# A change to a kernel

A Trainium2 kernel in raw Bass. Each change is traced through the code before it is run; then its result is given, and at the end why.

## The inputs

The reference program's inputs, by name, type and shape:

~~~text
x: float32 [8, 128, 512]
ctx_4096: float32 [8, 128, 512]
mask_BxSxS2_ff1: float32 [8, 128, 128]
L0_attn_Wq: float32 [512, 512]
L0_attn_bq: float32 [512]
L0_attn_Wk: float32 [512, 512]
L0_attn_bk: float32 [512]
L0_attn_Wv: float32 [512, 512]
L0_attn_bv: float32 [512]
L0_attn_Wo: float32 [512, 512]
L0_attn_bo: float32 [512]
L0_xattn_wq: float32 [512, 4096]
L0_xattn_wk: float32 [512, 1024]
L0_xattn_wv: float32 [512, 1024]
L0_xattn_wo: float32 [4096, 512]
L0_ffn_gate_qweight: int32 [64, 1376]
L0_ffn_gate_scales: float16 [4, 1376]
L0_ffn_gate_zeros: int32 [4, 172]
L0_ffn_up_qweight: int32 [64, 1376]
L0_ffn_up_scales: float16 [4, 1376]
L0_ffn_up_zeros: int32 [4, 172]
L0_ffn_down_qweight: int32 [172, 512]
L0_ffn_down_scales: float16 [11, 512]
L0_ffn_down_zeros: int32 [11, 64]
~~~

## The kernel

This version passes the check below. Parts that the changes do not touch are left out, as marked.

~~~python
from contextlib import ExitStack
import numpy as np
import concourse.bass as bass
from concourse import mybir
ALU = mybir.AluOpType
ACT = mybir.ActivationFunctionType
AX_X = mybir.AxisListType.X
F32 = mybir.dt.float32
F16 = mybir.dt.float16
BF16 = mybir.dt.bfloat16
I32 = mybir.dt.int32
U16 = mybir.dt.uint16
P = 128
NB, S, D = 8, 128, 512
# ... lines 15 to 18 left out
BH = HALF // S
# ... lines 20 to 22 left out
G, QH, DK = 8, 4, 128
INTER, GS, PACK = 1376, 128, 8
NI = -(-INTER // P)
# ... lines 26 to 32 left out
E_P = 8
# ... lines 34 to 37 left out
BLOCKS = NK * NHALF
TILES1 = 2 * BH
STEPS1 = BLOCKS * TILES1
FIRST = -TILES1 - 4
PAIRED = (0, 1), (G - 2, G - 1)
ORDER = ([(0, 0), (1, 0), (0, 1), (1, 1)] + [(g, h) for g in range(2, G - 2) for h in range(NHALF)]
         + [(G - 2, 0), (G - 1, 0), (G - 2, 1), (G - 1, 1)])
T0 = STEPS1 + 8
IDLE = 16
STEPS = len(ORDER) * BH
END = T0 + STEPS
def fill_plan():
# ... lines 50 to 52 left out
    plan += [(STEPS1 - 3 + h, "q", (0, h)) for h in range(QH)]
    plan += [(STEPS1 + 1, "k", (1,)), (STEPS1 + 2, "v", (1,))]
    plan += [(STEPS1 + 3, "q", (1, 0)), (STEPS1 + 4, "q", (1, 1)), (STEPS1 + 5, "q", (1, 2))]
    plan += [(STEPS1 + 6, "o", (4,)), (STEPS1 + 7, "o", (5,)), (STEPS1 + 7, "o", (6,))]
    plan += [(T0, "o", (7,)), (T0, "t", (0, 4))]
    plan += [(T0 + 1, "q", (1, 3)), (T0 + 1, "t", (0, 5)), (T0 + 1, "t", (0, 6)), (T0 + 2, "t", (0, 7))]
    for block in range(2, len(ORDER)):
        s = T0 + BH * (block - 1) - 1
        plan += [(s, "q", (block, 0)), (s, "k", (block,)), (s + 1, "q", (block, 1)), (s + 2, "q", (block, 2)),
                 (s + 3, "q", (block, 3)), (s + 3, "v", (block,))]
    plan += [(END - 5 + b, "t", (1, b)) for b in range(4)]
    plan.sort(key=lambda fill: fill[0])
    return plan
FILLS = fill_plan()
NF = len(FILLS)
ROPES = [f for f, (_, kind, _) in enumerate(FILLS) if kind in "qk"]
# ... lines 69 to 71 left out
def quiet(t):
    return all(FILLS[f][1] == "t" for f in fills_at(t))
def find_fill(kind, *what):
    return FILLS.index(next(f for f in FILLS if f[1] == kind and f[2] == what))
def ropes_before(f):
    return sum(1 for r in ROPES if r < f)
def first_fill(g):
    return min(f for f, (_, kind, what) in enumerate(FILLS) if kind in "kvq" and ORDER[what[0]][0] == g)
def last_fill(g):
    return max(f for f, (_, kind, what) in enumerate(FILLS) if kind in "kvq" and ORDER[what[0]][0] == g)
def last_merge(g):
    return BH * BLOCK_OF[(g, NHALF - 1)] + BH - 1
def weight_plan():
    qkv = {0: [39, 41, 42, 43, 44, 45], 1: [54, 55, 57, 58, 60, 61]}
    out = {0: [50, 52, 55, 58], 1: [T0 + 2, T0 + 3, T0 + 4, T0 + 5]}
    for g in range(2, G):
        s, room = FILLS[last_fill(g - 2)][0] + 1, FILLS[first_fill(g)][0] - FILLS[last_fill(g - 2)][0] - 1
        qkv[g] = [s + p for p in range(6)] if room >= 6 else [s, s, s + 1, s + 1, s + 2, s + 2]
        s = T0 + last_merge(g - 2) + 4
        out[g] = [s + h for h in range(QH)]
    return qkv, out
QKV_SLOT, OUT_SLOT = weight_plan()
W1_SLOT = {(3, 0): 7, (3, 1): 9, (3, 2): 10}
X_SLOT = {0: 5, 1: 7, 2: 10, 3: 12}
CTX_SLOT = {(1, 0): 9, (1, 1): 11, (1, 2): 15, (1, 3): 17, (0, 0): 25, (0, 1): 27, (0, 2): 31, (0, 3): 33}
# ... lines 97 to 103 stand in the diff
GATE_UP = ([(i, 0) for i in range(4)] + [(i, 1) for i in range(4)]
           + [(i, h) for i in range(4, NI) for h in range(NHALF)])
GU_POS = {ih: n for n, ih in enumerate(GATE_UP)}
# ... lines 107 to 112 stand in the diff
                   fq, fs, fz, stack_d, tables_d, ident_d, tri_d, cosq_d, sinq_d, cosk_d, sink_d, shq_d, shz_d, out):
    with ExitStack() as ctx:
        def sem(name):
            return ctx.enter_context(nc.semaphore(name))
        def sb(name, shape, dt, stack=ctx):
            return stack.enter_context(nc.sbuf_tensor(name, shape, dt))
        bank = [ctx.enter_context(nc.psum_tensor(f"bank{i}", [P, 512], F32)) for i in range(8)]
        res = sb("res", [P, NB, D], F32)
# ... lines 121 to 128 stand in the diff
        identb = sb("identb", [P, P], BF16)
        tri = sb("tri", [P, P], BF16)
        mbias = sb("mbias", [P, NB, S], BF16)
        bcol = sb("bcol", [P, 3, NK], F32)
        bcols = sb("bcols", [P, 3, NK], F32)
        cosq = sb("cosq", [P, S], F32)
        sinq = sb("sinq", [P, S], F32)
        cosk = sb("cosk", [P, S], F32)
        sink = sb("sink", [P, S], F32)
        shq = sb("shq", [P, 1], U16)
        shz = sb("shz", [P, PACK], I32)
        rden1 = sb("rden1", [P, 2, HC], F32)
        den2 = sb("den2", [P, 2, QH], F32)
        rden2 = sb("rden2", [P, 2, QH], F32)
        lnst = sb("lnst", [P, 2, 6], F32)
        lnmv = sb("lnmv", [P, 3, 2], F32)
        lnve, lnrs = sb("lnve", [P, 3, 1], F32), sb("lnrs", [P, 3, 1], F32)
        power = sb("power", [P, 1], F32)
        def at(kb, name, shape, dt):
            with ExitStack() as place:
                if kb:
                    sb(f"under_{name}", [P, int(kb * 512)], F16, place)
                return sb(name, shape, dt, place)
        qstk = at(0, "qstk", [P, 2, 4, HALF], F16)
        kstk = at(8, "kstk", [P, 2, 2, 4, HALF], F16)
        q1h, q1l = at(24, "q1h", [P, HALF], F16), at(25, "q1l", [P, HALF], F16)
        k1h, k1l = at(26, "k1h", [P, HALF], F16), at(27, "k1l", [P, HALF], F16)
        v1h = at(28, "v1h", [P, 2, BH, HC, HD1 + 1], F16)
        v1l = at(30.25, "v1l", [P, 2, BH, HC, HD1], F16)
        onrm = at(32.25, "onrm", [P, 2, P], F32)
        oTh, oTl = at(33.5, "oTh", [P, NK, T], F16), at(41.5, "oTl", [P, NK, T], F16)
        woTh, woTl = at(49.5, "woTh", [P, NK, D], F16), at(53.5, "woTl", [P, NK, D], F16)
        xs = [at(57.5, "xs0", [P, NK, HALF], F32), at(65.5, "xs1", [P, NK, HALF], F32)]
        w1s = [at(73.5, "w1s0", [P, 3, NK, P], F32), at(65.5, "w1s1", [P, 3, NK, P], F32)]
        w1h = [at(kb, f"w1h{c}", [P, 3, NK, P], F16) for c, kb in enumerate((79.5, 85.5, 155.5, 119.5))]
        w1l = [at(kb, f"w1l{c}", [P, 3, NK, P], F16) for c, kb in enumerate((82.5, 88.5, 158.5, 127.5))]
        qkf = at(91.5, "qkf", [P, 2, HALF], F32)
        woTs = at(95.5, "woTs", [P, NK, D], F32)
        mask_f = at(103.5, "mask_f", [P, NB, S], F32)
        bo_bc = at(107.5, "bo_bc", [P, D], F32)
        tri_f = at(109.5, "tri_f", [P, P], F32)
        tz, ts = at(110, "tz", [NR, D // PACK], I32), at(110.25, "ts", [NR, D], F16)
        znb = at(111.25, "znb", [NR, D], I32)
        z1, sw = at(113.25, "z1", [NR, D], F16), at(114.25, "sw", [NR, D], F16)
        cTh, cTl = at(139.5, "cTh", [P, NK, T], F16), at(147.5, "cTl", [P, NK, T], F16)
        xqs = at(57.5, "xqs", [P, NK, QH * DK], F32)
        xks, xvs = at(65.5, "xks", [P, NK, DK], F32), at(67.5, "xvs", [P, NK, DK], F32)
        xqh, xql = at(115.5, "xqh", [P, 2, NK, QH * DK], F16), at(123.5, "xql", [P, 2, NK, QH * DK], F16)
        xkh, xkl = at(131.5, "xkh", [P, 2, NK, DK], F16), at(133.5, "xkl", [P, 2, NK, DK], F16)
        xvh, xvl = at(135.5, "xvh", [P, 2, NK, DK], F16), at(137.5, "xvl", [P, 2, NK, DK], F16)
        rcos, rsin = at(79.5, "rcos", [P, 2, HALF], F32), at(83.5, "rsin", [P, 2, HALF], F32)
        rot = at(87.5, "rot", [P, 2, HALF], F32)
        q2h, q2l = at(0, "q2h", [P, 2, QH, HALF], F16), at(8, "q2l", [P, 2, QH, HALF], F16)
        k2h, k2l = at(91.5, "k2h", [P, 2, HALF], F16), at(93.5, "k2l", [P, 2, HALF], F16)
# ... lines 183 to 189 stand in the diff
        nib = at(42, "nib", [P, 3 * D], U16)
        dif = at(45, "dif", [P, 2, 3 * D], F16)
        deq = at(51, "deq", [P, 2, 3 * D], F32)
        wg_at = (63, 155.5, 99.5, 103.5)
        wgh = [at(kb, f"wgh{i}", [P, 2, D], F16) for i, kb in enumerate(wg_at)]
        wgl = [at(kb + 2, f"wgl{i}", [P, 2, D], F16) for i, kb in enumerate(wg_at)]
        wd_at = (67, 77.5, 159.5, 87.5, 89.5, 91.5, 93.5, 95.5, 97.5, 107.5, 109.5)
        wdh = [at(kb, f"wdh{i}", [P, D], F16) for i, kb in enumerate(wd_at)]
        wdl = [at(kb + 1, f"wdl{i}", [P, D], F16) for i, kb in enumerate(wd_at)]
        in_at = (115.5, 119.5, 123.5, 127.5, 131.5, 135.5, 139.5, 143.5, 147.5, 151.5, 0)
        inh = [at(kb, f"inh{i}", [P, T], F16) for i, kb in enumerate(in_at)]
        inl = [at(kb + 2, f"inl{i}", [P, T], F16) for i, kb in enumerate(in_at)]
        sig, gated = at(79.5, "sig", [P, 2, HALF], F32), at(83.5, "gated", [P, 2, HALF], F32)
        yh = at(4, "yh", [P, 2, D], F16)
        early_in, table_in, res_in, wo1_in, codes_tab_in = (
            sem("early_in"), sem("table_in"), sem("res_in"), sem("wo1_in"), sem("codes_tab_in"))
        w1_in, ctx_in, x_in = sem("w1_in"), [sem("ctx_in0"), sem("ctx_in1")], [sem(f"x_in{k}") for k in range(NK)]
        x_late, w1_first, bias_in = sem("x_late"), [sem(f"w1_first{i}") for i in range(6)], sem("bias_in")
        first_hi, first_lo, idle_zero, idle_done = sem("first_hi"), sem("first_lo"), sem("idle_zero"), sem("idle_done")
        xT_hi, xT_lo, cT_hi, cT_lo = sem("xT_hi"), sem("xT_lo"), sem("cT_hi"), sem("cT_lo")
        consts_ready, mask_ready, res_ready, zeroed, power_set = (
            sem("consts_ready"), sem("mask_ready"), sem("res_ready"), sem("zeroed"), sem("power_set"))
        scaled_bias, wo1_hi, wo1_ready = sem("scaled_bias"), sem("wo1_hi"), sem("wo1_ready")
        w1_hi, w1_lo = sem("w1_hi"), sem("w1_lo")
        piece_scaled, piece_hi = sem("piece_scaled"), sem("piece_hi")
        k1_psum, q1_psum, v1_psum = sem("k1_psum"), sem("q1_psum"), sem("v1_psum")
        k1_f32, q1_f32, v1_hi, v1_lo = sem("k1_f32"), sem("q1_f32"), sem("v1_hi"), sem("v1_lo")
        qk_hi, qk_lo = sem("qk_hi"), sem("qk_lo")
        k1_out, q1_out, stack_in = sem("k1_out"), sem("q1_out"), [sem("stack_in0"), sem("stack_in1")]
        s_psum, nmax_done, ebias_done, exp_done = sem("s_psum"), sem("nmax_done"), sem("ebias_done"), sem("exp_done")
        t_psum, pT_hi, pT_lo = sem("t_psum"), sem("pT_hi"), sem("pT_lo")
        pv_done, rden_done, onrm_done, oT_psum = sem("pv_done"), sem("rden_done"), sem("onrm_done"), sem("oT_psum")
        oT_hi, oT_lo = sem("oT_hi"), sem("oT_lo")
        ln_sum, ln_stat, ln_aggr, ln_ve, ln_rs, ln_out = (
            sem("ln_sum"), sem("ln_stat"), sem("ln_aggr"), sem("ln_ve"), sem("ln_rs"), sem("ln_out"))
        xt_hi, late_psum, late_hi, late_lo = sem("xt_hi"), sem("late_psum"), sem("late_hi"), sem("late_lo")
        xq_in, xkv_in, xo_in = sem("xq_in"), sem("xkv_in"), sem("xo_in")
        xq_hi, xq_lo, xo_hi, xo_lo = sem("xq_hi"), sem("xq_lo"), sem("xo_hi"), sem("xo_lo")
        fill_psum, fill_free, rope_rot, rope_hi, rope_lo = (
# ... lines 229 to 235 stand in the diff
            sem("f_nib"), sem("f_dif"), sem("f_deq"), sem("f_whi"), sem("f_wlo"), sem("f_dlo"))
        f_gate, f_up, f_sig, f_gated, f_inter, f_ihi, f_ilo = (
            sem("f_gate"), sem("f_up"), sem("f_sig"), sem("f_gated"), sem("f_inter"), sem("f_ihi"), sem("f_ilo"))
        f_y, f_y16, out_done = sem("f_y"), sem("f_y16"), sem("out_done")
        def split_products(pe, out_ap, ah, al, bh, bl, first, last):
            pe.matmul(out_ap, ah, bh, start=first, stop=False)
            pe.matmul(out_ap, ah, bl, start=False, stop=False)
            return pe.matmul(out_ap, al, bh, start=False, stop=last)
        def rope_out(f):
            _, kind, what = FILLS[f]
            if kind == "k":
# ... lines 247 to 253 left out
        def proj_bank(j, which):
            return bank[(3 * j + "kqv".index(which)) % 2]
        def turn_bank(u):
            return bank[4 + 3 * (u % 2)]
# ... lines 258 to 261 left out
        def _(sp):
# ... lines 263 to 276 left out
            def bring_keys(j):
# ... lines 278 to 280 left out
                for slot, part in enumerate((0, 1, 0)):
                    for side in range(2):
                        rows = slice(slot * ROWS + side * HD1, slot * ROWS + (side + 1) * HD1)
                        sp.dma_start(kstk[rows, j % 2, side, :, :],
                                     stack_d[j % 2, part].rearrange("(p s d) t -> s d p t", s=2, d=HD1)[side]
                                     ).then_inc(stack_in[j % 2], 16)
            def stack_rows(j):
# ... lines 288 to 290 left out
                    sp.wait_ge(s_psum, TILES1 * (j - 1))
                bring_keys(j)
                sp.wait_ge(q1_out, 32 * (j + 1))
# ... lines 294 to 305 stand in the diff
                    sp.dma_start(dst[:, :, :], w.rearrange("(k p) n -> p k n", p=P)[:, :, g * DK:(g + 1) * DK]).then_inc(xkv_in, 16)
            def load_o(g):
                if g == 0:
                    sp.wait_ge(wo1_ready, NK)
                    sp.wait_ge(mask_ready, 1)
                    sp.wait_ge(res_ready, NB)
# ... lines 312 to 317 stand in the diff
                if i >= 2:
                    sp.wait_ge(f_deq, i - 1)
                sp.dma_start(qst[:, i % 2, :].rearrange("p (m n) -> p m n", m=3),
                             fq[i].rearrange("m p n -> p m n")).then_inc(codes_in[i % 2], 16)
                sp.dma_start(tst[:, i % 2, :, :],
                             tables_d[:, 3 * i:3 * i + 3, :].rearrange("t m n -> t (m n)").partition_broadcast(P)).then_inc(codes_in[i % 2], 16)
# ... lines 324 to 336 left out
            for dst, src in ((ident, ident_d), (tri_f, tri_d)):
# ... lines 338 to 358 left out
            stack_rows(3)
            sp.dma_start(woTs[:, :, :], woT.rearrange("(k p) n -> p k n", p=P)).then_inc(wo1_in, 16)
            sp.wait_ge(tab_ready, 2)
# ... lines 362 to 381 stand in the diff
                sp.dma_start(out[b], res[:, b, :]).then_inc(out_done, 16)
# ... lines 383 to 389 stand in the diff
            nc.gpsimd.tensor_copy(identb[:, :], ident[:, :]).then_inc(consts_ready, 1)
            nc.gpsimd.tensor_copy(tri[:, :], tri_f[:, :]).then_inc(consts_ready, 1)
# ... lines 392 to 430 left out
            def pieces(t):
                for (c, i), slot in W1_SLOT.items():
                    if slot == t:
                        w1_piece(c, i)
                for g in POOL_QKV:
                    for piece in range(6):
                        if QKV_SLOT[g][piece] == t:
                            qkv_piece(g, piece)
                for g in POOL_OUT:
                    for h in range(QH):
                        if OUT_SLOT[g][h] == t:
# ... lines 442 to 448 left out
            def rotated_lo(f):
                r = ropes_before(f)
                hi, lo = rope_out(f)
                pool.wait_ge(rope_hi, r + 1)
# ... lines 453 to 461 stand in the diff
            def scale_codes(i):
                pool.wait_ge(f_dif, i + 1)
# ... lines 464 to 474 left out
            def inverse_sds(layer, t):
                for (norm, b), slot in APPLY_SLOT.items():
                    if norm == layer and slot == t + 1:
                        inverse_sd(layer * NB + b)
            for t in range(FIRST, END + 7):
                j, n, v = t // TILES1, t % TILES1, t - T0
# ... lines 481 to 491 left out
                if 0 <= v < STEPS:
# ... lines 493 to 496 left out
                for i in CODES_SLOT:
                    if CODES_SLOT[i] == t:
                        scale_codes(i)
                inverse_sds(0, t)
            for i in range(len(CODES_SLOT), NI):
# ... lines 502 to 505 left out
        def _(act):
            def split_hi(dst, src, e):
                return nc.scalar.activation(dst, src, ACT.Copy, scale=2.0 ** e)
            def w1_split_hi(c, i):
# ... lines 510 to 513 left out
                split_hi(w1h[c][:, i, :, :], w1s[c % 2][:, i, :, :], E_W).then_inc(w1_hi, 1)
# ... lines 515 to 535 left out
            def v1_out(j):
                act.wait_ge(v1_psum, j + 1)
                if j >= 2:
                    act.wait_ge(pv_done, TILES1 * (j - 1))
# ... lines 540 to 542 left out
            def exps1(u):
# ... lines 544 to 546 left out
                split_hi(ebias[:, u % 2, :], nmax[:, u % 2, :], -2 * E_QK - 2).then_inc(ebias_done, 1)
# ... lines 548 to 550 left out
                for j in range(4):
                    last = nc.scalar.activation(prob[:, u % 2, j * S:(j + 1) * S],
                                                bank[2 + u % 2][:, j * S:(j + 1) * S], ACT.Exp,
                                                bias=ebias[:, u % 2, j:j + 1], scale=2.0 ** (-2 * E_QK) / 4)
                last.then_inc(exp_done, 1)
            def p1_hi(u):
                act.wait_ge(t_psum, u + 1)
                if u >= 2:
# ... lines 559 to 565 stand in the diff
                if piece == 4:
                    act.wait_ge(xkv_in, 32 * (g + 1))
                if g == 1:
# ... lines 569 to 573 left out
                split_hi(dst, src, E_W).then_inc(xq_hi, 1)
            def o_weight_hi(g, h):
# ... lines 576 to 579 left out
                split_hi(xoh[:, g % 2, h, :], xos[:, h, :], E_W).then_inc(xo_hi, 1)
            def rotated_hi(f):
                r, n = ropes_before(f), FILLS[f][2][0]
                hi, _ = rope_out(f)
# ... lines 584 to 587 left out
            def values_hi(f):
                n = FILLS[f][2][0]
                act.wait_ge(fill_psum, f + 1)
                if n >= 2:
                    act.wait_ge(c_pv, BH * (n - 1))
                split_hi(v2h[:, n % 2, :, :], bank[f % 2][:, :].rearrange("p (b d) -> p b d", b=BH),
                         E_V2 - E_X - E_W).then_inc(v2_hi, 1)
            def turned_hi(f):
                b = FILLS[f][2][1]
                act.wait_ge(fill_psum, f + 1)
                split_hi(aTh[:, :, b * S:(b + 1) * S], by_k(bank[f % 2][:, :]), E_X).then_inc(xt_hi, 1)
            def late_turned_hi(b):
                act.wait_ge(late_psum, b - BH + 1)
                split_hi(aTh[:, :, b * S:(b + 1) * S], by_k(bank[4 + b % 2][:, :]), E_X).then_inc(late_hi, 1)
            def weight_pieces(t):
                for g in range(len(POOL_QKV), G):
                    for piece in range(6):
                        if QKV_SLOT[g][piece] == t:
                            qkv_hi(g, piece)
                for g in range(len(POOL_OUT), G):
                    for h in range(QH):
# ... lines 609 to 620 left out
            def x_split_hi(half, k):
                act.wait_ge(x_in[k] if half == 0 else x_late, 16)
                split_hi(aTh[:, k, half * HALF:(half + 1) * HALF], xs[0][:, k, :], E_X).then_inc(xT_hi, 1)
# ... lines 624 to 627 left out
            def bring_first_queries():
                act.wait_ge(q1_out, 32)
                for slot, part in enumerate((2, 2, 3)):
                    act.dma_start(qstk[slot * ROWS:(slot + 1) * ROWS, 0, :, :],
                                  stack_d[0, part].rearrange("(p r) t -> r p t", r=ROWS)).then_inc(stack_in[0], 16)
# ... lines 633 to 640 left out
            for i, e in enumerate((E_QK, E_QK, E_V1)):
                split_hi(bcols[:, i, :], bcol[:, i, :], e).then_inc(scaled_bias, 1)
            w1_split_hi(0, 2)
            for t in range(FIRST, T0):
                j, n = t // TILES1, t % TILES1
                rotations(t)
                if 0 <= t < STEPS1:
                    exps1(t)
                if 1 <= t <= STEPS1:
# ... lines 650 to 665 left out
                for k, slot in X_SLOT.items():
                    if slot == t:
                        x_split_hi(1, k)
                weight_pieces(t)
                bank_splits(t)
            def exps(v):
# ... lines 672 to 678 stand in the diff
                    last = nc.scalar.activation(prob[:, v % 2, j * S:(j + 1) * S],
                                                bank[2 + v % 2][:, j * S:(j + 1) * S], ACT.Exp,
                                                bias=ebias[:, v % 2, j:j + 1], scale=2.0 ** (-E_QK - E_Q2),
# ... lines 682 to 691 stand in the diff
                    act.wait_ge(c_wo, v - 1)
                split_hi(o2h[:, v % 2, :, :], bank[5][:, :].rearrange("p (h t) -> p h t", h=QH), -E_P).then_inc(c_o_hi, 1)
            def weights_hi(i):
                act.wait_ge(f_deq, i + 1)
                if i == 2:
                    act.wait_ge(xo_lo, QH * G)
# ... lines 698 to 704 left out
            def gate_sigmoid(n):
# ... lines 706 to 708 left out
                nc.scalar.activation(sig[:, n % 2, :], bank[2 * (n % 2)][:, :], ACT.Sigmoid,
                                     scale=2.0 ** (-E_X - E_W)).then_inc(f_sig, 1)
            def inter_hi(n):
                i, half = GATE_UP[n]
                act.wait_ge(f_inter, n + 1)
                nc.scalar.activation(inh[i][:, half * HALF:(half + 1) * HALF], gated[:, n % 2, :],
# ... lines 715 to 727 stand in the diff
                bank_splits(t)
                if t in LATE_TURN:
                    late_turned_hi(LATE_TURN[t])
# ... lines 731 to 737 left out
            for n in range(len(GU_USE), len(GATE_UP)):
                if n % 2 == 0 and n // 2 + 1 < NI and n >= 6:
# ... lines 740 to 743 left out
        def _(dve):
            def split_lo(dst, src, hi, e):
                return nc.vector.scalar_tensor_tensor(out=dst, in0=src, scalar=2.0 ** e, in1=hi,
                                                      op0=ALU.mult, op1=ALU.subtract)
            def w1_split_lo(c, i):
                dve.wait_ge(w1_hi, 3 * c + i + 1)
                split_lo(w1l[c][:, i, :, :], w1s[c % 2][:, i, :, :], w1h[c][:, i, :, :], E_W).then_inc(w1_lo, 1)
            def ctx_split(half, k):
# ... lines 752 to 755 left out
                split_lo(cTl[:, k, cols], xs[half][:, k, :], cTh[:, k, cols], E_X).then_inc(cT_lo, 1)
            def wo1_split(k):
# ... lines 758 to 760 left out
                split_lo(woTl[:, k, :], woTs[:, k, :], woTh[:, k, :], E_W).then_inc(wo1_ready, 1)
            def v1_split_lo(j):
                dve.wait_ge(v1_hi, j + 1)
                split_lo(v1l[:, j % 2, :, :, :].rearrange("p b h d -> p (b h) d"),
# ... lines 765 to 767 left out
            def row_max1(u):
# ... lines 769 to 771 left out
                nc.vector.tensor_reduce(nmax[:, u % 2, :], bank[2 + u % 2][:, :].rearrange("p (h k) -> p h k", h=4),
                                        AX_X, ALU.max, negate=True).then_inc(nmax_done, 1)
            def p1_lo(u):
# ... lines 775 to 781 stand in the diff
                    dve.wait_ge(oT_psum, w - 1)
                o = bank[5][:, 0:HC * (HD1 + 1)].rearrange("p (h d) -> p h d", h=HC)
                nc.vector.reciprocal(rden1[:, w % 2, :].unsqueeze(2), o[:, :, HD1:HD1 + 1]).then_inc(rden_done, 1)
# ... lines 785 to 788 left out
            def turned_out(j):
# ... lines 790 to 792 left out
                nc.vector.tensor_scalar(oTh[:, c, cols], bank[6][:, :], bias, None, ALU.add).then_inc(oT_hi, 1)
                dve.wait_ge(oT_hi, j + 1)
                nc.vector.scalar_tensor_tensor(out=oTl[:, c, cols], in0=bank[6][:, :], scalar=bias, in1=oTh[:, c, cols],
# ... lines 796 to 812 left out
            def add_self(f):
# ... lines 814 to 816 left out
                nc.vector.scalar_tensor_tensor(out=res[:, b, :], in0=bank[f % 2][:, :], scalar=2.0 ** (-E_V1 - E_W),
                                               in1=res[:, b, :], op0=ALU.mult, op1=ALU.add).then_inc(fill_free, 1)
            def turned_lo(f):
                layer, b = FILLS[f][2]
                dve.wait_ge(xt_hi, sum(1 for k in FILLS[:f + 1] if k[1] == "t"))
                split_lo(aTl[:, :, b * S:(b + 1) * S], by_k(bank[f % 2][:, :]), aTh[:, :, b * S:(b + 1) * S],
# ... lines 823 to 831 left out
            def rotation_parts(f):
# ... lines 833 to 838 left out
                for dst, src, to, table in ((rcos, every, every, cos), (rsin, hi, lo, sin), (rsin, lo, hi, sin)):
                    last = nc.vector.scalar_tensor_tensor(
# ... lines 841 to 843 left out
            def values_lo(f):
                n = FILLS[f][2][0]
                dve.wait_ge(v2_hi, n + 1)
                split_lo(v2l[:, n % 2, :, :], bank[f % 2][:, :].rearrange("p (b d) -> p b d", b=BH),
                         v2h[:, n % 2, :, :], E_V2 - E_X - E_W).then_inc(fill_free, 1)
            def consume(f):
                kind = FILLS[f][1]
                if kind in "kq":
                    rotation_parts(f)
                if kind == "v":
                    values_lo(f)
                if kind == "t":
                    turned_lo(f)
                if kind == "o":
                    add_self(f)
                    statistics(0, FILLS[f][2][0])
            def qkv_lo(g, piece):
# ... lines 861 to 864 left out
                split_lo(dst, src, hi, E_W).then_inc(xq_lo, 1)
            def o_weight_lo(g, h):
                dve.wait_ge(xo_hi, QH * (g - len(POOL_OUT)) + h + 1)
                split_lo(xol[:, g % 2, h, :], xos[:, h, :], xoh[:, g % 2, h, :], E_W).then_inc(xo_lo, 1)
            def weight_pieces(t):
                for g in range(len(POOL_QKV), G):
                    for piece in range(6):
                        if QKV_SLOT[g][piece] == t:
                            qkv_lo(g, piece)
                for g in range(len(POOL_OUT), G):
                    for h in range(QH):
                        if OUT_SLOT[g][h] == t:
                            o_weight_lo(g, h)
            def apply_norms(t):
                for (layer, b), slot in APPLY_SLOT.items():
                    if slot == t:
                        normalised(layer, b)
            def row_max(v):
# ... lines 883 to 885 left out
                nc.vector.tensor_reduce(nmax[:, v % 2, :], bank[2 + v % 2][:, :].rearrange("p (h k) -> p h k", h=QH),
                                        AX_X, ALU.max, negate=True).then_inc(c_nmax, 1)
            def row_sum_inverse(v):
                dve.wait_ge(c_exp, v + 1)
                if v >= 2:
# ... lines 891 to 900 stand in the diff
                    dve.wait_ge(c_wo, v - 1)
                split_lo(o2l[:, v % 2, :, :], bank[5][:, :].rearrange("p (h t) -> p h t", h=QH), o2h[:, v % 2, :, :],
                         -E_P).then_inc(c_o_lo, 1)
            def add_out(v):
# ... lines 905 to 908 left out
                nc.vector.scalar_tensor_tensor(out=r, in0=bank[6 + v % 2][:, :], scalar=2.0 ** (-E_V2 - E_W),
# ... lines 910 to 935 left out
            def gate_times_up(n):
# ... lines 937 to 939 left out
                nc.vector.tensor_tensor(gated[:, n % 2, :], bank[2 * (n % 2)][:, :], sig[:, n % 2, :],
# ... lines 941 to 955 left out
            def x_split_lo(half, k):
                cols = slice(half * HALF, (half + 1) * HALF)
                dve.wait_ge(xT_hi, half * NK + k + 1)
                split_lo(aTl[:, k, cols], xs[0][:, k, :], aTh[:, k, cols], E_X).then_inc(xT_lo, 1)
# ... lines 960 to 969 left out
            for t in range(FIRST, T0):
# ... lines 971 to 978 left out
                if 0 <= t < STEPS1:
                    row_max1(t)
                if 2 <= t <= STEPS1 + 1:
# ... lines 982 to 991 left out
                for k, slot in X_SLOT.items():
                    if slot == t - 1:
                        x_split_lo(1, k)
                for (half, k), slot in CTX_SLOT.items():
                    if slot == t:
                        ctx_split(half, k)
                for k, slot in WO1_SLOT.items():
                    if slot == t:
# ... lines 1000 to 1009 left out
            for t in range(T0, END + 7):
                v = t - T0
                if 4 <= v < STEPS + 4:
# ... lines 1013 to 1030 stand in the diff
                    consume(f)
                if t in LATE_TURN:
                    late_turned_lo(LATE_TURN[t])
                for i in CODES_SLOT:
                    if WEIGHTS_SLOT.get(i) == t:
                        weights_lo(i)
                    if CODES_SLOT[i] == t:
# ... lines 1038 to 1042 left out
            for n in range(len(GU_USE), len(GATE_UP)):
                if n % 2 == 0 and n // 2 + 1 < NI and n >= 6:
                    weights_lo(n // 2 + 1)
                gate_times_up(n)
                if n % 2 == 1 and 5 <= (n + 5) // 2 < NI:
                    codes((n + 5) // 2)
                inter_lo(n)
            def add_ffn(b):
                dve.wait_ge(f_y, b + 1)
                nc.vector.tensor_scalar(yh[:, b % 2, :], bank[4 + b % 4][:, :], 2.0 ** (-E_I - E_W), None,
# ... lines 1053 to 1060 left out
        def _(pe):
            pe_ = nc.tensor
            def project(dst, wh, wl, xh, xl, cols):
                for k in range(NK):
                    last = split_products(pe_, dst, wh[k], wl[k], xh[:, k, cols], xl[:, k, cols], k == 0, k == NK - 1)
                return last
            def project_rows(dst, xh, xl, wh, wl, t0):
                for k in range(NK):
                    last = split_products(pe_, dst, xh[:, k, t0:t0 + S], xl[:, k, t0:t0 + S], wh[k], wl[k],
                                          k == 0, k == NK - 1)
                return last
            def project_part(dst, wh, wl, cols, part, first=False):
                for k in (2 * part, 2 * part + 1):
# ... lines 1074 to 1090 left out
            def queries1(j, part):
# ... lines 1092 to 1096 left out
                last = project_part(proj_bank(j, "q")[:, :], w1h[c][:, 1, :, :], w1l[c][:, 1, :, :], cols, part)
                if part == 1:
                    last.then_inc(q1_psum, 1)
            def values1(j, b):
# ... lines 1101 to 1104 left out
                last = project_rows(proj_bank(j, "v")[:, b * P:(b + 1) * P], aTh, aTl, [w1h[c][:, 2, k, :] for k in range(NK)],
                                    [w1l[c][:, 2, k, :] for k in range(NK)], half * HALF + b * S)
                if b == BH - 1:
                    last.then_inc(v1_psum, 1)
            def scores1(u):
                j, n = u // TILES1, u % TILES1
                t = slice(n // 2 * S, (n // 2 + 1) * S)
# ... lines 1112 to 1117 left out
                dst = bank[2 + u % 2][:, :].rearrange("p (h k) -> p h k", h=4)
                pe_.matmul(dst, identb[:, :], tri[:, :].unsqueeze(1).to_broadcast([P, 4, S]), start=True, stop=False)
                for i in range(2):
                    pair = 2 * (n % 2) + i
                    last = pe_.matmul(dst[:, 2 * i:2 * i + 2, :], qstk[0:3 * ROWS, j % 2, pair, t],
                                      kstk[0:3 * ROWS, j % 2, :, pair, t], start=False, stop=(i == 1))
                last.then_inc(s_psum, 1)
            def turn1(u):
                pe.wait_ge(exp_done, u + 1)
                if u >= 2:
                    pe.wait_ge(pT_lo, u - 1)
                for j in range(4):
                    last = pe_.transpose(turn_bank(u)[:, j * S:(j + 1) * S], prob[:, u % 2, j * S:(j + 1) * S], ident[:, :])
                last.then_inc(t_psum, 1)
            def weigh1(u):
                j, n = u // TILES1, u % TILES1
                b = n // 2
                pe.wait_ge(pT_lo, u + 1)
                if n == 0:
                    pe.wait_ge(v1_lo, j + 1)
                if n % 2 == 0 and u >= 2:
                    pe.wait_ge(onrm_done, j * BH + b)
# ... lines 1140 to 1146 stand in the diff
                last.then_inc(pv_done, 1)
            def turn_out1(w):
                j, b = w // BH, w % BH
# ... lines 1150 to 1152 left out
                pe_.transpose(bank[6][:, b * S:(b + 1) * S], onrm[:, w % 2, :], ident[:, :]).then_inc(oT_psum, 1)
            def fill(f):
                _, kind, what = FILLS[f]
                dst = bank[f % 2]
# ... lines 1157 to 1162 left out
                if kind in "kvq":
# ... lines 1164 to 1167 left out
                    if kind == "k" and n == 0:
                        pe.wait_ge(cT_lo, NHALF * NK)
                if kind == "q":
# ... lines 1171 to 1174 left out
                elif kind == "k":
                    last = project(dst[:, :], [xkh[:, i, k, :] for k in range(NK)], [xkl[:, i, k, :] for k in range(NK)],
                                   cTh, cTl, cols)
                elif kind == "v":
                    for b in range(BH):
                        last = project_rows(dst[:, b * P:(b + 1) * P], cTh, cTl, [xvh[:, i, k, :] for k in range(NK)],
                                            [xvl[:, i, k, :] for k in range(NK)], cols.start + b * S)
                elif kind == "o":
# ... lines 1183 to 1186 left out
                    for k in range(NK):
                        last = split_products(pe_, dst[:, :], oTh[:, k, b * S:(b + 1) * S], oTl[:, k, b * S:(b + 1) * S],
                                              woTh[:, k, :], woTl[:, k, :], k == 0, k == NK - 1)
                else:
                    layer, b = what
                    pe.wait_ge(ln_out, layer * NB + b + 1)
                    for k in range(NK):
                        last = pe_.transpose(dst[:, k * P:(k + 1) * P], res[:, b, k * P:(k + 1) * P], ident[:, :])
                last.then_inc(fill_psum, 1)
            def late_turn(b):
                pe.wait_ge(ln_out, NB + b + 1)
# ... lines 1198 to 1204 stand in the diff
                    last = pe_.transpose(bank[4 + b % 2][:, k * P:(k + 1) * P], res[:, b, k * P:(k + 1) * P], ident[:, :])
                last.then_inc(late_psum, 1)
            def scores(v):
                n = v // BH
                b, t = batch_of(v), slice(v % BH * S, (v % BH + 1) * S)
# ... lines 1210 to 1213 left out
                if v < 2:
                    pe.wait_ge(exp_done, STEPS1 - 1 + v)
                else:
                    pe.wait_ge(c_exp, v - 1)
                full = bank[2 + v % 2]
                pe_.matmul(full[:, :].rearrange("p (h k) -> p h k", h=QH), identb[:, :],
                           mbias[:, b, :].unsqueeze(1).to_broadcast([P, QH, S]), start=True, stop=False)
                for h in range(QH):
                    dst = full[:, h * S:(h + 1) * S]
                    pe_.matmul(dst, q2h[:, n % 2, h, t], k2h[:, n % 2, t], start=False, stop=False)
# ... lines 1224 to 1249 stand in the diff
                if v % BH == 0:
                    pe.wait_ge(xo_lo, 4 * (g + 1))
                if v >= 2:
# ... lines 1253 to 1255 left out
                for h in range(QH):
                    last = split_products(pe_, bank[6 + v % 2][:, :], o2h[:, v % 2, h, :], o2l[:, v % 2, h, :],
                                          xoh[:, g % 2, h, :], xol[:, g % 2, h, :], h == 0, h == QH - 1)
                last.then_inc(c_wo, 1)
            def gate_up(n):
# ... lines 1261 to 1265 left out
                if n == 1:
                    pe.wait_ge(c_exp, STEPS)
# ... lines 1268 to 1271 left out
                for m, done in ((0, f_gate), (1, f_up)):
                    project(bank[2 * (n % 2) + m][:, :], [wgh[i % 4][:, m, k * P:(k + 1) * P] for k in range(NK)],
                            [wgl[i % 4][:, m, k * P:(k + 1) * P] for k in range(NK)], aTh, aTl, cols).then_inc(done, 1)
            def down(b):
                pe.wait_ge(f_ilo, GU_POS[(NI - 1, b // BH)] + 1)
                if b == 0:
                    pe.wait_ge(f_dlo, NI)
# ... lines 1279 to 1281 left out
                for k in range(NI):
                    last = split_products(pe_, bank[4 + b % 4][:, :], inh[k][:, b * S:(b + 1) * S], inl[k][:, b * S:(b + 1) * S],
                                          wdh[k][:, :], wdl[k][:, :], k == 0, k == NI - 1)
# ... lines 1285 to 1291 stand in the diff
                if 0 <= t < STEPS1:
                    scores1(t)
                if j + 2 < BLOCKS and n in (4, 5):
# ... lines 1295 to 1301 left out
                if 3 <= t <= STEPS1 + 2:
                    weigh1(t - 3)
                if 1 <= t <= STEPS1:
                    turn1(t - 1)
                if 6 <= t <= STEPS1 + 4 and t % 2 == 0:
# ... lines 1307 to 1309 left out
            for t in range(T0, END + 7):
                v = t - T0
                if v < STEPS:
# ... lines 1313 to 1320 stand in the diff
                    fill(f)
                if 3 <= v <= STEPS + 2:
# ... lines 1323 to 1331 left out
def constants():
    ar = np.arange
    inv = (1.0 / np.float32(10000.0) ** (ar(0, DK, 2, dtype=np.float32) / np.float32(DK))).astype(np.float32)
    ang = (ar(S, dtype=np.float32)[None, :] * inv[:, None]).astype(np.float32)
# ... lines 1336 to 1339 left out
    part = ar(P)
    return {
        "ident": np.eye(P, dtype=np.float32),
        "tri": np.where(part[None, :] > part[:, None], np.float32(NEG), np.float32(0)).astype(np.float32),
        "cosq": cos * root, "sinq": sin * root, "cosk": cos, "sink": sin,
        "shq": (4 * (part % 4)).astype(np.uint16)[:, None],
        "shz": np.tile((4 * ar(PACK)).astype(np.int32)[None, :], (P, 1)),
    }
def layout(inputs):
    a = {k: np.asarray(v) for k, v in inputs.items()}
# ... lines 1350 to 1361 left out
    def k_tiles(v, n):
        return wide(v, NI * n).reshape(NK, -1, NI, n).transpose(2, 1, 0, 3).reshape(NI, -1, NK * n)
# ... lines 1364 to 1395 left out
~~~

## The check

Each version is built for the chip and then run in the instruction-level simulator with its race detector on. The run must end, and the outputs must be finite and agree with the reference within bounds. A version can fail by a data race, a semaphore race, a deadlock, NaN or inf, wrong values, a read of memory that it has not written, or a refusal by the build. The simulator fills memory that was never written with NaN and refuses most reads of bytes that still belong to an earlier tile.

## Change 1, to the kernel above

~~~diff
--- before.py
+++ after.py
@@ -97,7 +97,6 @@
 WO1_SLOT = {0: 35, 1: 39, 2: 41, 3: 43}
 TABLE_SLOT, MASK_SLOT, BIAS_SLOT = 19, 23, 17
 POOL_QKV, POOL_OUT = (0,), (0,)
-LOADS = sorted([(QKV_SLOT[g - 1][3], "qkv", g) for g in range(2, G)] + [(OUT_SLOT[g - 1][3], "o", g) for g in range(2, G)])
 APPLY_SLOT = {(0, b): FILLS[find_fill("o", b)][0] + 1 for b in range(NB)}
 APPLY_SLOT.update({(1, b): T0 + BH * (BLOCK_OF[(G - 1, b // BH)]) + b % BH + 5 for b in range(NB)})
 LATE_TURN = {APPLY_SLOT[(1, b)] + 1: b for b in range(BH, NB)}
@@ -107,6 +106,8 @@
 EARLY_GU = {END - 1: [0], END + 1: [1], END + 3: [2], END + 5: [3]}
 CODES_SLOT = {0: T0 + 48, 1: T0 + 50, 2: T0 + 53, 3: T0 + 57, 4: T0 + 62}
 WEIGHTS_SLOT = {0: T0 + 50, 1: T0 + 52, 2: T0 + 56, 3: T0 + 61}
+LOAD_CODES = {0: T0 + 4, 1: T0 + 6}
+LOAD_CODES.update({i + 2: slot + 1 for i, slot in CODES_SLOT.items() if slot < T0 + 60})
 GU_USE = {0: END, 1: END + 2, 2: END + 4, 3: END + 6}
 LAST_TILE = {b: max(v for v in range(STEPS) if ORDER[v // BH][1] * BH + v % BH == b) for b in range(NB)}
 def decoder_kernel(nc, x, xT, ctxT, mask, wqT, wkT, wvT, woT, bq, bk, bv, bo, xwq, xwk, xwv, xwo,
@@ -121,8 +122,7 @@
         aTh = sb("aTh", [P, NK, T], F16)
         aTl = sb("aTl", [P, NK, T], F16)
         prob = sb("prob", [P, 2, 512], F32)
-        pTh = sb("pTh", [P, 2, 512], F16)
-        pTl = sb("pTl", [P, 2, 512], F16)
+        pT = sb("pT", [P, 2, 2, 512], F16)
         nmax = sb("nmax", [P, 2, 4], F32)
         ebias = sb("ebias", [P, 2, 4], F32)
         ident = sb("ident", [P, P], F32)
@@ -183,7 +183,7 @@
         v2h, v2l = at(95.5, "v2h", [P, 2, BH, DK], F16), at(97.5, "v2l", [P, 2, BH, DK], F16)
         xos = at(99.5, "xos", [P, QH, D], F32)
         xoh, xol = at(107.5, "xoh", [P, 2, QH, D], F16), at(69.5, "xol", [P, 2, QH, D], F16)
-        pnrm = at(16, "pnrm", [P, 2, 512], F32)
+        pn = at(16, "pn", [P, 2, 2, 512], F16)
         o2h, o2l = at(20, "o2h", [P, 2, QH, S], F16), at(22, "o2l", [P, 2, QH, S], F16)
         qst = at(24, "qst", [P, 2, 3 * D], U16)
         tst = at(30, "tst", [P, 2, 2, 3 * D], F16)
@@ -229,7 +229,8 @@
             sem("fill_psum"), sem("fill_free"), sem("rope_rot"), sem("rope_hi"), sem("rope_lo"))
         v2_hi = sem("v2_hi")
         c_s, c_nmax, c_ebias, c_exp = sem("c_s"), sem("c_nmax"), sem("c_ebias"), sem("c_exp")
-        c_rden, c_pnrm, c_t, c_pT_hi, c_pT_lo = sem("c_rden"), sem("c_pnrm"), sem("c_t"), sem("c_pT_hi"), sem("c_pT_lo")
+        c_rden, c_pnrm, c_pn_hi, c_pn_lo = sem("c_rden"), sem("c_pnrm"), sem("c_pn_hi"), sem("c_pn_lo")
+        c_pT_in = [sem("c_pT_in0"), sem("c_pT_in1")]
         c_pv, c_o_hi, c_o_lo, c_wo, c_acc = sem("c_pv"), sem("c_o_hi"), sem("c_o_lo"), sem("c_wo"), sem("c_acc")
         tab_step, tab_ready, tab_out, codes_in = sem("tab_step"), sem("tab_ready"), sem("tab_out"), [sem("codes_in0"), sem("codes_in1")]
         f_nib, f_dif, f_deq, f_whi, f_wlo, f_dlo = (
@@ -294,12 +295,13 @@
                 for slot, part in enumerate((2, 2, 3)):
                     sp.dma_start(qstk[slot * ROWS:(slot + 1) * ROWS, j % 2, :, :],
                                  stack_d[j % 2, part].rearrange("(p r) t -> r p t", r=ROWS)).then_inc(stack_in[j % 2], 16)
-            def load_qkv(g):
+            def load_q(g):
                 if g == 0:
                     sp.wait_ge(cT_lo, NHALF * NK)
                 else:
                     sp.wait_ge(xq_lo, 6 * (g - 1) + 4)
                 sp.dma_start(xqs[:, :, :], xwq.rearrange("(k p) n -> p k n", p=P)[:, :, g * QH * DK:(g + 1) * QH * DK]).then_inc(xq_in, 16)
+            def load_kv(g):
                 if g >= 1:
                     sp.wait_ge(xq_lo, 6 * g)
                 for dst, w in ((xks, xwk), (xvs, xwv)):
@@ -312,6 +314,14 @@
                 else:
                     sp.wait_ge(xo_lo, 4 * g)
                 sp.dma_start(xos[:, :, :], xwo.rearrange("(h p) n -> p h n", p=P)[:, g * QH:(g + 1) * QH, :]).then_inc(xo_in, 16)
+            def turn_probabilities(v):
+                sp.wait_ge(c_pn_lo, v + 1)
+                if v >= 2:
+                    sp.wait_ge(c_pv, v - 1)
+                else:
+                    sp.wait_ge(pv_done, STEPS1)
+                sp.dma_start_transpose(pT[:, v % 2, :, :].rearrange("p c (h q) -> p (c h) q", q=S),
+                                       pn[:, v % 2, :, :].rearrange("p c k -> p (c k)")).then_inc(c_pT_in[v % 2], 16)
             def load_codes(i):
                 if i == 0:
                     sp.wait_ge(fill_free, find_fill("o", NB - 1) + 1)
@@ -362,20 +372,30 @@
             for t, src in enumerate((z1, sw)):
                 sp.dma_start(tables_d[t], src[:, :]).then_inc(tab_out, 16)
             stack_rows(4)
-            load_qkv(0)
+            load_q(0)
+            load_kv(0)
             stack_rows(5)
             stack_rows(6)
             sp.wait_ge(tab_out, 32)
             load_o(0)
             stack_rows(7)
-            load_qkv(1)
+            load_q(1)
+            load_kv(1)
             load_o(1)
-            for _, kind, g in LOADS:
-                if kind == "qkv":
-                    load_qkv(g)
-                else:
-                    load_o(g)
-            for i in range(NI):
+            for t in range(STEPS1 - 8, END + 1):
+                if 1 <= t - T0:
+                    turn_probabilities(t - T0 - 1)
+                for g in range(2, G):
+                    if QKV_SLOT[g - 1][3] + 1 == t:
+                        load_q(g)
+                    if QKV_SLOT[g - 1][5] + 1 == t:
+                        load_kv(g)
+                    if OUT_SLOT[g - 1][3] + 1 == t:
+                        load_o(g)
+                for i, slot in LOAD_CODES.items():
+                    if slot == t:
+                        load_codes(i)
+            for i in range(len(LOAD_CODES), NI):
                 load_codes(i)
             for b in range(NB):
                 sp.wait_ge(ln_out, 2 * NB + b + 1)
@@ -383,7 +403,7 @@
             sp.wait_ge(out_done, 16 * NB)
         @block.gpsimd
         def _(pool):
-            nc.gpsimd.memset(pTh[:, 0, :], 0.0).then_inc(idle_zero, 1)
+            nc.gpsimd.memset(pT[:, 0, 0, :], 0.0).then_inc(idle_zero, 1)
             nc.gpsimd.memset(power[:, :], -0.5).then_inc(power_set, 1)
             pool.wait_ge(power_set, 1)
             pool.wait_ge(early_in, 32)
@@ -453,9 +473,7 @@
                 nc.gpsimd.tensor_tensor(lo, rot[:, r % 2, :], hi, ALU.subtract).then_inc(rope_lo, 1)
             def p_norm(v):
                 pool.wait_ge(c_rden, v + 1)
-                if v >= 2:
-                    pool.wait_ge(c_t, v - 1)
-                nc.gpsimd.tensor_tensor(pnrm[:, v % 2, :].rearrange("p (h k) -> p h k", h=QH),
+                nc.gpsimd.tensor_tensor(prob[:, v % 2, :].rearrange("p (h k) -> p h k", h=QH),
                                         prob[:, v % 2, :].rearrange("p (h k) -> p h k", h=QH),
                                         rden2[:, v % 2, :].unsqueeze(2).to_broadcast([P, QH, S]),
                                         ALU.mult).then_inc(c_pnrm, 1)
@@ -559,7 +577,7 @@
                     act.wait_ge(pv_done, u - 1)
                 else:
                     act.wait_ge(idle_done, 1)
-                split_hi(pTh[:, u % 2, :], turn_bank(u)[:, :], E_P).then_inc(pT_hi, 1)
+                split_hi(pT[:, u % 2, 0, :], turn_bank(u)[:, :], E_P).then_inc(pT_hi, 1)
             def qkv_hi(g, piece):
                 if piece == 0:
                     act.wait_ge(xq_in, 16 * (g + 1))
@@ -672,7 +690,7 @@
                 act.wait_ge(c_nmax, v + 1)
                 if v >= 2:
                     act.wait_ge(c_exp, v - 1)
-                    act.wait_ge(c_pnrm, v - 1)
+                    act.wait_ge(c_pn_lo, v - 1)
                 split_hi(ebias[:, v % 2, :], nmax[:, v % 2, :], -E_QK - E_Q2).then_inc(c_ebias, 1)
                 act.wait_ge(c_ebias, v + 1)
                 for j in range(QH):
@@ -682,10 +700,10 @@
                                                 accum_out=den2[:, v % 2, j:j + 1])
                 last.then_inc(c_exp, 1)
             def p_hi(v):
-                act.wait_ge(c_t, v + 1)
+                act.wait_ge(c_pnrm, v + 1)
                 if v >= 2:
-                    act.wait_ge(c_pv, v - 1)
-                split_hi(pTh[:, v % 2, :], bank[4][:, :], E_P).then_inc(c_pT_hi, 1)
+                    act.wait_ge(c_pT_in[v % 2], 16 * (v // 2))
+                split_hi(pn[:, v % 2, 0, :], prob[:, v % 2, :], E_P).then_inc(c_pn_hi, 1)
             def o_hi(v):
                 act.wait_ge(c_pv, v + 1)
                 if v >= 2:
@@ -715,13 +733,11 @@
                                      ACT.Copy).then_inc(f_ihi, 1)
             for t in range(T0, END + 7):
                 v = t - T0
+                if 1 <= v <= STEPS:
+                    p_hi(v - 1)
                 rotations(t)
                 weight_pieces(t)
-                if v < STEPS and not quiet(t):
-                    exps(v)
-                if 1 <= v <= STEPS:
-                    p_hi(v - 1)
-                if v < STEPS and quiet(t):
+                if v < STEPS:
                     exps(v)
                 if 2 <= v <= STEPS + 1:
                     o_hi(v - 2)
@@ -775,7 +791,7 @@
                 dve.wait_ge(pT_hi, u + 1)
                 if u >= 2:
                     dve.wait_ge(pv_done, u - 1)
-                split_lo(pTl[:, u % 2, :], turn_bank(u)[:, :], pTh[:, u % 2, :], E_P).then_inc(pT_lo, 1)
+                split_lo(pT[:, u % 2, 1, :], turn_bank(u)[:, :], pT[:, u % 2, 0, :], E_P).then_inc(pT_lo, 1)
             def normalise(w):
                 dve.wait_ge(pv_done, 2 * w + 2)
                 if w >= 2:
@@ -891,10 +907,8 @@
                     dve.wait_ge(c_pnrm, v - 1)
                 nc.vector.reciprocal(rden2[:, v % 2, :], den2[:, v % 2, :]).then_inc(c_rden, 1)
             def p_lo(v):
-                dve.wait_ge(c_pT_hi, v + 1)
-                if v >= 2:
-                    dve.wait_ge(c_pv, v - 1)
-                split_lo(pTl[:, v % 2, :], bank[4][:, :], pTh[:, v % 2, :], E_P).then_inc(c_pT_lo, 1)
+                dve.wait_ge(c_pn_hi, v + 1)
+                split_lo(pn[:, v % 2, 1, :], prob[:, v % 2, :], pn[:, v % 2, 0, :], E_P).then_inc(c_pn_lo, 1)
             def o_lo(v):
                 dve.wait_ge(c_o_hi, v + 1)
                 if v >= 2:
@@ -1013,18 +1027,16 @@
                     add_out(v - 4)
                     if LAST_TILE[batch_of(v - 4)] == v - 4:
                         statistics(1, batch_of(v - 4))
+                if 1 <= v <= STEPS:
+                    p_lo(v - 1)
                 if v < STEPS:
                     row_max(v)
                 weight_pieces(t - 1)
                 apply_norms(t)
-                if 1 <= v <= STEPS and quiet(t):
-                    p_lo(v - 1)
                 if v < STEPS:
                     row_sum_inverse(v)
                 for f in fills_at(t)[:1]:
                     consume(f)
-                if 1 <= v <= STEPS and not quiet(t):
-                    p_lo(v - 1)
                 if 2 <= v <= STEPS + 1:
                     o_lo(v - 2)
                 for f in fills_at(t)[1:]:
@@ -1140,7 +1152,7 @@
                 for i in range(4):
                     h = 2 * (2 * (n % 2) + i // 2) + i % 2
                     dst = bank[5][:, h * (HD1 + 1):(h + 1) * (HD1 + 1)]
-                    ph, pl = (t[:, u % 2, i * S:(i + 1) * S] for t in (pTh, pTl))
+                    ph, pl = (pT[:, u % 2, part, i * S:(i + 1) * S] for part in range(2))
                     pe_.matmul(dst, ph, v1h[:, j % 2, b, h, :], start=True, stop=False)
                     pe_.matmul(dst[:, 0:HD1], ph, v1l[:, j % 2, b, h, :], start=False, stop=False)
                     last = pe_.matmul(dst, pl, v1h[:, j % 2, b, h, :], start=False, stop=True)
@@ -1198,7 +1210,7 @@
                 if b >= BH + 2:
                     pe.wait_ge(late_lo, b - BH - 1)
                 elif b == BH:
-                    pe.wait_ge(c_pT_lo, STEPS)
+                    pe.wait_ge(pT_lo, STEPS1)
                 else:
                     pe.wait_ge(c_o_lo, STEPS)
                 for k in range(NK):
@@ -1224,26 +1236,17 @@
                     pe_.matmul(dst, q2h[:, n % 2, h, t], k2l[:, n % 2, t], start=False, stop=False)
                     last = pe_.matmul(dst, q2l[:, n % 2, h, t], k2h[:, n % 2, t], start=False, stop=(h == QH - 1))
                 last.then_inc(c_s, 1)
-            def turn(v):
-                pe.wait_ge(c_pnrm, v + 1)
-                if v >= 1:
-                    pe.wait_ge(c_pT_lo, v)
-                else:
-                    pe.wait_ge(pT_lo, STEPS1)
-                for h in range(QH):
-                    last = pe_.transpose(bank[4][:, h * S:(h + 1) * S], pnrm[:, v % 2, h * S:(h + 1) * S], ident[:, :])
-                last.then_inc(c_t, 1)
             def weigh(v):
                 n = v // BH
-                pe.wait_ge(c_pT_lo, v + 1)
+                pe.wait_ge(c_pT_in[v % 2], 16 * (v // 2 + 1))
                 if v % BH == 0:
                     pe.wait_ge(fill_free, find_fill("v", n) + 1)
                 if v >= 1:
                     pe.wait_ge(c_o_lo, v)
                 else:
                     pe.wait_ge(onrm_done, BLOCKS * BH)
-                split_products(pe_, bank[5][:, :], v2h[:, n % 2, v % BH, :], v2l[:, n % 2, v % BH, :], pTh[:, v % 2, :],
-                               pTl[:, v % 2, :], True, True).then_inc(c_pv, 1)
+                split_products(pe_, bank[5][:, :], v2h[:, n % 2, v % BH, :], v2l[:, n % 2, v % BH, :], pT[:, v % 2, 0, :],
+                               pT[:, v % 2, 1, :], True, True).then_inc(c_pv, 1)
             def merge(v):
                 g = ORDER[v // BH][0]
                 pe.wait_ge(c_o_lo, v + 1)
@@ -1285,7 +1288,7 @@
                 last.then_inc(f_y, 1)
             pe.wait_ge(idle_zero, 1)
             for i in range(IDLE):
-                last = pe_.matmul(bank[7][:, :], pTh[:, 0, 0:P], pTh[:, 0, :], start=True, stop=True)
+                last = pe_.matmul(bank[7][:, :], pT[:, 0, 0, 0:P], pT[:, 0, 0, :], start=True, stop=True)
             last.then_inc(idle_done, 1)
             for t in range(FIRST, T0):
                 j, n = t // TILES1, t % TILES1
@@ -1313,8 +1316,6 @@
                     scores(v)
                 for f in fills_at(t)[:1]:
                     fill(f)
-                if 1 <= v <= STEPS:
-                    turn(v - 1)
                 if 2 <= v <= STEPS + 1:
                     weigh(v - 2)
                 for f in fills_at(t)[1:]:
~~~

### Trace

1. Inventory, in diff order.
- `LOADS` is removed. `LOAD_CODES` is added.
- `pTh`, `pTl` become `pT[P,2,2,512]` F16.
- `pnrm` F32 at 16 KiB becomes `pn` F16 at 16 KiB.
- `c_t`, `c_pT_hi`, `c_pT_lo` give way to `c_pn_hi`, `c_pn_lo` and `c_pT_in[2]`.
- `load_qkv` splits into `load_q` and `load_kv`. `turn_probabilities` is added on SP, and SP's load loop is rewritten.
- The idle memset uses `pT`. `p_norm` works in place on `prob`.
- `p1_hi` and `p1_lo` are renamed onto `pT`. `exps` waits on `c_pn_lo`. `p_hi` and `p_lo` write `pn`. ACT and DVE order changes.
- `weigh1`, `late_turn` (bank 4), `weigh` and the idle matmuls change. PE `turn` is removed.

2. Constants. BLOCKS = 4*2 = 8 and TILES1 = 8, so STEPS1 = 64, T0 = 72, STEPS = 64, END = 136. `LOAD_CODES` = {0:T0+4, 1:T0+6, 2:T0+49, 3:T0+51, 4:T0+54, 5:T0+58}. Slot T0+62 is excluded, so the keys are 0..5, the length is 6, and `range(len(LOAD_CODES), NI)` continues at 6.

3. Space. `pT` is 2*2*512*2 = 4096 bytes, equal to the old pair. `pn` is 4096 bytes at 16..20 KiB, equal to `pnrm`, and stops where `o2h` begins. One semaphore is added net; about 125 are named, under the 256 on the core, of which some are reserved.

4. `pn` overlays `kstk` (8..24 KiB). Could `p_hi(0)` write while `scores1` reads? It waits `c_pnrm` 1, which follows `c_rden`, `c_exp` and `c_s` of tile 0. PE issues `scores(0)` after every `scores1`, and the Trainium skill's TensorE page says matmuls complete in program order. Ordered.

5. `pn` reuse. Tile 2 writes slot 0: `act.wait_ge(c_pT_in[0], 16)` means transfer 0 is complete. Tile 63 waits `c_pT_in[1]` >= 496, i.e. the 31 transfers of tiles 1..61. `p_lo(v)` has no such wait but waits `c_pn_hi` v+1, which sits behind it. Transfer v waits `c_pn_lo` v+1, hence both halves are written. Could two transfers share one semaphore in flight? Transfer 2 needs `p_lo(2)`, which needs `p_hi(2)`, which needed count 16. So the skill's DMA warning about shared counts does not bite.

6. `pT` reuse. Transfer 0 and transfer 1 wait `pv_done` 64. All 64 `weigh1` calls increment it, each after `pT_lo`, so the ACT and DVE writes of the first phase precede too. Transfer 2 waits `c_pv` 1, the end of `weigh(0)`; transfer 63 waits 62, the end of `weigh(61)`. `weigh(0)` waits 16, `weigh(1)` waits 16 on the other semaphore, and `weigh(63)` waits 512 = 32 transfers of slot 1. The last call, v = 63, occurs at t = 136, which `range(56, 137)` includes.

7. Layout and legality of the transpose. The source is [128, 1024] F16, column (c h k); the destination is [128, 8, 128], partition k, index (c h), inner q. The old PE transpose gave bank[4][k, h*128+q] from pnrm[q, h*128+k], so blockwise transposing yields exactly hi and lo in that layout. The dtype is 2-byte, the partition count is a multiple of 16, the destination is SBUF and the issuer is SP, as the skill's DMA Transpose section demands. Printed lines show no other transposing stream; transfers on the one SP stream are not the two-stream corruption case. The block convention of the 3-D destination is not stated by the skill and is a residual doubt.

8. In-place `prob`. `p_norm(v)` writes after `c_rden` v+1, itself after `c_exp` v+1. `p_hi` reads after `c_pnrm`. `p_lo` reads after `c_pn_hi`. `exps(2)` overwrites slot 0 after `c_pn_lo` 1, so all three are finished. `den2` reuse follows through the same chain; `rden2` retains `c_pnrm` v-1. The removed `c_t` wait protected only `pnrm`. Input and output of the GpSimd instruction are the same elements, all in SBUF.

9. Numbers. The old scale 2^8 was applied to the normalised value, and it still is: at most 256 in F16, the remainder by `split_lo`. Values agree.

10. Can ACT or DVE lock? At t = T0+v ACT begins with `p_hi(v-1)`, needing `p_norm(v-1)` of Pool's previous step, which needs `row_sum_inverse(v-1)` of DVE's previous step. DVE's `p_lo(v-1)` needs that `p_hi`. `row_max(v)` needs `scores(v)`, which PE issues before its own `weigh(v-2)`. `weigh(v-2)` needs SP's step t-1. Nothing points forward. Pool's rotation placement (481 to 496) and ACT's `rotations` body are left out, so that link cannot be checked.

11. SP's loads. Fills of block n, for n of 2 and up, start at T0+4n-5 and end three later. QKV slots: group 2 [7,7,8,8,9,9], group 3 11..16, group 4 19..24, group 6 35..40, group 7 [43,43,44,44,45,45], relative to T0. `load_q(2)` comes at 58 and `load_kv(2)` at 62, both inside the range. Group 3: loads at T0+9 and T0+10, used from T0+11. Group 7: T0+39 and T0+41, used from T0+43. Every load precedes its use.

12. Output slots: group 2 15..18, group 3 19..22. `load_o(3)` is at T0+19 and ACT uses it at T0+19. Is that a cycle? SP step 19 first does transfer 18, needing `p_hi(18)`, which ACT now issues before `weight_pieces`, and `p_lo(18)`, which DVE issues before its pieces. Then it waits `xo_lo` 12, given by DVE's `weight_pieces(t - 1)` at step 19. That comes after `row_max(19)`, fed by `scores(19)` through `c_exp` 18. None waits for ACT's group 3 piece. It closes because `p_hi` moved to the front.

13. Early code loads. `qst` and `tst` cover 24..42 KiB, over `q1h`..`oTh` and 0.5 KiB of `oTl`. Load 0 waits `fill_free` past "o" 7, whose matmuls are the last readers of `oTh` and `oTl`; earlier users lie behind it. Loads 2 and 5 wait `f_deq` 1 and 4, made by Pool at T0+48 and T0+57, each a step before. The tables in DRAM are covered by `tab_out` 32.

14. Bank 4. With `turn` gone its last old users are `turn1`, `p1_hi` and `p1_lo`; `late_turn(4)` waits `pT_lo` 64. Bank 7 for `merge(1)` sits on PE behind `weigh1(63)`, which waited `pT_lo` 64. Both ordered. The idle memset and matmuls use the same `pT[:, 0, 0, :]`, and `idle_done` guards the first overwrite.

15. Weighing. No fault follows from the printed lines. The riskiest access is the transposing DMA into `pT`, closed by `sp.wait_ge(c_pv, v - 1)` and `pe.wait_ge(c_pT_in[v % 2], 16 * (v // 2 + 1))`. Next is the tight `load_o(3)` step, closed by ACT's new order. The left-out rotation order and the transpose convention keep some doubt. The forecast is a pass.

Verdict before the run: it passes the check (chance of passing: 77 in 100).

### Result

The version passed the check. It also gave the right result on a Trainium2 chip.

## Why change 1 passed

A near version deadlocked:

~~~text
DeadlockException: Deadlock detected!
simulate(): machine quiescent with 6 timeline(s) still parked — deadlock:
  Core 0: DVE waits for ACT, ACT waits for SP, SP waits for DVE.
  Core 0: DVE is stuck at I-4798 (EventSemaphore, just before kernel.py:908): c_exp (Sem192) is 7 and must be >= 8. ACT I-2456 (Activation, kernel.py:697) would add 1, but comes 8 instructions after I-2444, where ACT is stuck; 56 more instructions would add to it.
[cut]
~~~

From that version to this one:

~~~diff
--- before.py
+++ after.py
@@ -383,5 +383,5 @@
             load_kv(1)
             load_o(1)
-            for t in range(STEPS1, END + 1):
+            for t in range(STEPS1 - 8, END + 1):
                 if 1 <= t - T0:
                     turn_probabilities(t - T0 - 1)
~~~

The easiest break is in SP's rewritten load loop. It now issues a load only if its slot lies in the range, where the old `LOADS` list issued every one. `QKV_SLOT[1]` is `[54, 55, 57, 58, 60, 61]`, so `load_q(2)` falls at t = 59 and `load_kv(2)` at t = 62. `for t in range(STEPS1 - 8, END + 1)` starts at 56 and covers both.

The near version starts at 64 and never issues either. `xq_in` then stops at 32, while `qkv_hi(2, 0)` on ACT needs `act.wait_ge(xq_in, 16 * (g + 1))`, 48. Group 2's first pieces fall at T0+7, where `weight_pieces(t)` precedes `exps(7)`. ACT therefore parks with `c_exp` at 7. DVE's `row_sum_inverse(7)` needs 8, exactly as the message says, and 7 + 1 + 56 gives the 64 tiles. SP's wait on DVE is likely `c_pn_lo` 8 in `turn_probabilities(7)`. The message does not print ACT's semaphore, but the only differing line fixes it.

The rule comes from the code: each group's load must be issued, and nothing that SP waits for ahead of it may depend on work behind the consumer's wait for it. The transposes into `pT` are ordered by `c_pn_lo`, `c_pv` (`pv_done` for the first two) and `c_pT_in`.

The trace in hindsight. The forecast was right. Step 11 decided it: it placed both group 2 loads inside the loop's range, the fact that the near version breaks. One statement there is false: "`load_q(2)` comes at 58". `QKV_SLOT[1][3]` is 58 and the code adds 1, so it comes at 59, still inside the range. No other false step was found on recounting. Step 7's doubt about the block order of the 3-D transpose destination is settled by the correct values in the simulator and on the chip. Step 10's doubt about the left-out rotation order is settled as regards deadlock by the completed runs.

To carry over. When a list of loads is replaced by a loop that issues each load at a matching step, compute the earliest and latest slot and check that both lie inside the loop's range. A skipped load leaves its consumer's wait short for ever, unless a later load raises the same semaphore.
